# A change to a kernel

A Trainium2 kernel in raw Bass. Each change is traced through the code before it is run; then its result is given, and at the end why.

## The inputs

The reference program's inputs, by name, type and shape:

~~~text
x: float32 [4, 1024, 256]
ctx_768: float32 [4, 77, 192]
mask_BxS2_bk0: bool [4, 77]
L0_xattn_ln_x_g: float32 [192]
L0_xattn_ln_x_b: float32 [192]
L0_xattn_ln_l_g: float32 [256]
L0_xattn_ln_l_b: float32 [256]
L0_xattn_qn_g: float32 [64]
L0_xattn_kn_g: float32 [64]
L0_xattn_Wq: float32 [256, 256]
L0_xattn_Wkv: float32 [512, 192]
L0_xattn_Wlkv: float32 [512, 256]
L0_xattn_Wo: float32 [256, 256]
L0_xattn_bo: float32 [256]
L0_ffn_gate_w: float32 [64, 256]
L0_ffn_gate_bias: float32 [64]
L0_ffn_w_gate: float32 [64, 256, 128]
L0_ffn_w_up: float32 [64, 256, 128]
L0_ffn_w_down: float32 [64, 128, 256]
~~~

## The kernel

This version passes the check below. Parts that the changes do not touch are left out, as marked.

~~~python
from contextlib import ExitStack
import numpy as np
import concourse.bass as bass
from concourse import mybir
F32 = mybir.dt.float32
F32R = mybir.dt.float32r
BF16 = mybir.dt.bfloat16
U32 = mybir.dt.uint32
I32 = mybir.dt.int32
U8 = mybir.dt.uint8
ALU = mybir.AluOpType
ACT = mybir.ActivationFunctionType
AX = mybir.AxisListType
P = 128
B, S, D = 4, 1024, 256
NCTX, DCTX = 77, 192
H, DH = 4, 64
TPB = S // P
QT = 4
QW = QT * P
NKT = TPB + 1
NCP = NCTX + 1
NK = S + NCP
STEPS = [(0, 1), (2, 3), (4, 5), (6, 7), (8,)]
VW = DH + 1
E, TOPK, G, TG, CAP = 64, 8, 8, 4, 256
EG = E // G
I = 128
ROUTE_SCALE = 2.5
NTOK = B * S
DUMP = CAP
ROW = D + 1 + E
LN_EPS = 1e-5
RMS_EPS = 1e-8
BIG = 1e30
MAGIC = 0x5F3759DF
SIDE = 3
RING = 8
class Plan:
    def __init__(self, first, second, keys, route0, route1):
        self.tasks = []
        self.units = []
        self.steps = []
        self.blocks = []
        self.first, self.second, self.keys = first, second, keys
        self.route0, self.route1 = route0, route1
        key_tasks = self.key_tasks() if keys else []
        if first:
            self.maxes(1, 0)
            route = self.route_tasks(0)
            if keys:
                self.add("stats")
            for h in range(H):
                mine = self.mix(self.part(route, [0, 16, 24, 31, 31], h),
                                self.part(key_tasks, [0, 2, 12, 23, 28], h))
                if h == 0:
                    mine = [("idle",)] * 14 + mine
                if h + 1 < H:
                    self.block(1, h, self.mix(mine, self.max_tasks(1, h + 1)))
                else:
                    self.block(1, h, mine + (self.max_tasks(0, 0) if second else []))
        else:
            if keys:
                self.add("stats")
            for t in key_tasks:
                self.add(*t)
            if second:
                self.maxes(0, 0)
        route = self.route_tasks(1)
        if route1 == "project":
            route = [t for t in route if t[0] in ("proj", "store")]
        elif route1 == "rest":
            route = [t for t in route if t[0] not in ("proj", "store")]
        if not route1:
            route = []
        if second:
            for h in range(H):
                mine = self.part(route, [0, 14, 25, 31, 31], h)
                self.block(0, h, self.mix(mine, self.max_tasks(0, h + 1) if h + 1 < H else []))
        else:
            for t in route:
                self.add(*t)
    def part(self, tasks, cuts, h):
        n = len(tasks)
        return tasks[n * cuts[h] // cuts[-1]:n * cuts[h + 1] // cuts[-1]]
    def mix(self, a, b):
        out, i, j = [], 0, 0
        while i < len(a) or j < len(b):
            if j >= len(b) or (i < len(a) and i * len(b) <= j * len(a)):
                out.append(a[i])
                i += 1
            else:
                out.append(b[j])
                j += 1
        return out
    def add(self, kind, *args):
        if kind in ("ln_turn", "qk", "v", "q_turn", "k_turn", "max", "max_ctx", "qb", "proj", "hn_turn", "logits",
                    "pos"):
            self.units.append((kind, *args))
        if kind == "scores":
            self.steps.append(args)
            if args[2] == 0:
                self.blocks.append(args[:2])
        self.tasks.append((kind, *args))
    def key_tasks(self):
        out = [("z", 0), ("z", 1), ("ln_turn", 0)]
        behind = []
        for j in range(NKT):
            for t in (("qk", j), ("v", j), ("ln_turn", j + 1)):
                if t[0] == "ln_turn":
                    if j + 2 < NKT:
                        out.append(("z", j + 2))
                    if j + 1 == NKT:
                        continue
                out.append(t)
                for _ in range(2):
                    if behind:
                        out.append(behind.pop(0))
            if j % 2 == 1 or j == NKT - 1:
                pair = j // 2
                behind += [("rs", pair), ("norm", pair), ("hi", pair), ("lo", pair)]
                for k in range(2 * pair, j + 1):
                    if k < TPB:
                        behind.append(("q_turn", k))
                    behind.append(("k_turn", k))
        return out + behind + [("kv_done",)]
    def max_tasks(self, x, h):
        out = [("max", x, h, t, half) for t in range(QT) for half in range(2)]
        return out + [("max_ctx", x, h), ("neg", x, h), ("qb", x, h)]
    def maxes(self, x, h):
        for t in self.max_tasks(x, h):
            self.add(*t)
    def route_tasks(self, x):
        out = [("proj", x, t, h) for t in range(QT) for h in range(H)]
        out += [("store", x), ("hn_scale", x), ("hn", x, 0)]
        for t in range(QT):
            out.append(("hn_turn", x, t))
            if t + 1 < QT:
                out.append(("hn", x, t + 1))
            out.append(("logits", x, t))
        return out + [("gates", x), ("groups", x), ("best", x), ("pos", x), ("slots", x), ("weights", x),
                      ("scatter", x)]
    def block(self, x, h, side):
        side = list(side)
        n = len(STEPS)
        self.add("scores", x, h, 0)
        done = 0
        slots = 2 * n - 1
        at = 0
        for s in range(n):
            for kind in ("scores", "values"):
                if kind == "scores":
                    if s + 1 >= n:
                        continue
                    self.add("scores", x, h, s + 1)
                else:
                    self.add("values", x, h, s)
                at += 1
                upto = len(side) * at // slots
                for t in side[done:upto]:
                    self.add(*t)
                done = upto
        self.add("o_copy", x, h)
def build(nc, a, out):
    with ExitStack() as ctx:
        def sem(name):
            return ctx.enter_context(nc.semaphore(name))
        slot_rows = nc.dram_tensor("slot_rows", [E * CAP, ROW], F32).ap()
        odd_sum = nc.dram_tensor("odd_sum", [NTOK + DUMP, D], F32).ap()
        first_sem = sem("loaded")
        s = {"loaded": first_sem}
        names = ["const_made", "rows_free", "vec_step", "pool_step", "x_loaded", "xres_loaded", "xres_based", "ctx_loaded",
                 "mask_loaded", "mask_made", "stats_done", "z_made", "unit_full", "emptied_act", "emptied_vec",
                 "summed", "normed", "hi_made", "lo_made", "head_copied0", "head_copied1", "head_copied2", "head_copied3", "neg_made", "scores_full", "probs_made",
                 "values_done", "o_copied", "x2_stored", "hn_scaled", "hn_made", "sel_made", "slots_made",
                 "rows_made",
                 *[f"w_loaded{n}" for n in range(RING)], *[f"x_in{n}" for n in range(RING)],
                 "rows_turned", "turned_copied", "gate_up", "silu_made", "h_made", "y_full", "y_made", "add_done"]
        for n in names:
            s[n] = sem(n)
        last = s[names[-1]]
        scattered, added, filled = sem("scattered"), [sem("added_even"), sem("added_odd")], sem("filled")
        def fresh():
            nc.all_engine_barrier(sems_to_clear=range(first_sem.num, last.num + 1))
        with ExitStack() as p1:
            phase1(nc, a, out, slot_rows, odd_sum, s, scattered, filled, fresh, p1)
        with ExitStack() as p2:
            phase2(nc, a, out, slot_rows, odd_sum, s, added, fresh, p2)
def rsqrt(v, link, x, shifted, y, t):
    link(v.tensor_scalar(shifted, x.bitcast(U32), 1, None, ALU.logical_shift_right))
    link(v.tensor_scalar(y.bitcast(I32), shifted, -1.0, float(MAGIC), ALU.mult, ALU.add))
    for _ in range(3):
        link(v.scalar_tensor_tensor(t, y, -0.5, y, ALU.mult, ALU.mult))
        link(v.tensor_tensor(t, t, x, ALU.mult))
        link(v.scalar_tensor_tensor(y, t, 1.5, y, ALU.add, ALU.mult))
def phase1(nc, a, out, slot_rows, odd_sum, s, scattered, filled, fresh, ctx):
    def sb(name, shape, dt=F32):
        return ctx.enter_context(nc.sbuf_tensor(name, shape, dt))
# ... lines 199 to 209 left out
    tri = sb("tri", [P, P], BF16)
    ones = sb("ones_b", [P, P], BF16)
    one_row = sb("one_row", [1, P], F32R)
    slot_base = sb("slot_base", [P, E])
    group_no = sb("group_no", [P, G])
    token_id = sb("token_id", [P, TPB])
    K = sb("K", [P, H, NK], F32R)
    Kb = sb("Kb", [VW, H, NK], F32R)
    Kn = sb("Kn", [P, H, NK], F32R)
    V = sb("V", [P, H, NKT, VW])
    Vn = sb("Vn", [P, H, NKT, VW])
    Q = [sb("Q0", [P, H, QW], F32R), sb("Q1", [P, H, QW], F32R)]
    Q1n = sb("Q1n", [P, H, QW], F32R)
    QL = [sb("QL0", [P, H, QT, VW]), sb("QL1", [P, H, QT, VW])]
# ... lines 224 to 236 left out
    st_v, st_y, st_t, st_r = (sb(n, [P, NKT]) for n in ("st_v", "st_y", "st_t", "st_r"))
    st_i = sb("st_i", [P, NKT], U32)
    ln_s, ln_nb = sb("ln_s", [P, NKT]), sb("ln_nb", [P, NKT])
    z = sb("z", [P, 2, D])
    lnT = sb("lnT", [P, 2, 2, P])
    raw = sb("raw", [P, 4, 2 * H, DH])
    sq = sb("sq", [P, 2, 2 * H, DH])
    NR = 2 * 2 * H
    rs_v, rs_y, rs_t = (sb(n, [P, 2, NR]) for n in ("rs_v", "rs_y", "rs_t"))
    rs_i = sb("rs_i", [P, 2, NR], U32)
    st = sb("st", [P, 2, 2 * H, 2 * DH])
    mp = sb("mp", [P, QT, 3])
    mx = sb("mx", [P, QT])
    bnC, mvC = sb("bnC", [P, QT, 6]), sb("mvC", [P, QT, 2])
    c_v, c_y, c_t, c_nb = (sb(n, [P, QT]) for n in ("c_v", "c_y", "c_t", "c_nb"))
    c_i = sb("c_i", [P, QT], U32)
    rden = sb("rden", [P, 1])
    rows = [sb("rows0", [P, QT, ROW]), sb("rows1", [P, QT, ROW])]
    hnT = sb("hnT", [P, 2, 2, P])
    th = sb("th", [P, QT, E])
    sc, sfc, rep, sel, wsel, key = (sb(n, [P, QT, E]) for n in ("sc", "sfc", "rep", "sel", "wsel", "key"))
    g8 = sb("g8", [P, QT, G, 8])
    gs, gmask, pen = (sb(n, [P, QT, G]) for n in ("gs", "gmask", "pen"))
    gm8, v8, k8, adj = (sb(n, [P, QT, 8]) for n in ("gm8", "v8", "k8", "adj"))
    gi = sb("gi", [P, QT, 8], U32)
    gif = sb("gif", [P, QT, 8])
    geq = sb("geq", [P, QT, G, TG])
    selb = sb("selb", [P, QT, E], BF16)
    carry = sb("carry", [P, QT + 1, E], BF16)
    wden = sb("wden", [P, QT])
    not_full = sb("not_full", [P, 1], I32)
    slot_idx = [sb("slot_idx0", [P, QT, 8], U32), sb("slot_idx1", [P, QT, 8], U32)]
    ps_s = ctx.enter_context(nc.psum_tensor("ps_s", [P, 2, 2, QW], F32))
    ps_o = ctx.enter_context(nc.psum_tensor("ps_o", [P, QW], F32))
    ps_u = ctx.enter_context(nc.psum_tensor("ps_u", [P, SIDE, 512], F32))
    setup(nc, a, out, slot_rows, s, locals())
    main = locals()
    fresh()
    attend(nc, a, out, slot_rows, odd_sum, s, scattered, filled, main, Plan(False, True, True, False, False), -1)
    fresh()
    with nc.Fori(0, B - 1) as b:
        attend(nc, a, out, slot_rows, odd_sum, s, scattered, filled, main, Plan(True, True, True, True, True), b)
        fresh()
    attend(nc, a, out, slot_rows, odd_sum, s, scattered, filled, main, Plan(True, False, False, True, "project"), B - 1)
    fresh()
    not_full = count_full(nc, s, main)
    fresh()
    with nc.If(not_full > 0):
        attend(nc, a, out, slot_rows, odd_sum, s, scattered, filled, main, Plan(False, False, False, False, "rest"), B - 1)
        fresh()
def count_full(nc, s, m):
    counts, few = m["ps_u"][:, 0, 0:E], m["wden"]
    with nc.Block() as block:
        @block.tensor
        def _(pe):
            pe.matmul(counts, m["ones"][:], m["carry"][:, 0, :], start=True, stop=True).then_inc(s["unit_full"], 1)
        @block.vector
        def _(v):
            v.wait_ge(s["unit_full"], 1)
            v.tensor_scalar(m["key"][:, 0, :], counts, float(CAP), None, ALU.is_lt).then_inc(s["vec_step"], 1)
            v.wait_ge(s["vec_step"], 1)
            v.tensor_reduce(few[:, 0:1], m["key"][:, 0, :], AX.X, ALU.add).then_inc(s["vec_step"], 1)
            v.wait_ge(s["vec_step"], 2)
            v.tensor_copy(m["not_full"][:], few[:, 0:1])
    return nc.values_load(m["not_full"][0:1, 0:1], min_val=0, max_val=E)
def setup(nc, a, out, slot_rows, s, m):
    with ExitStack() as ctx:
        empty = m["rows"][0][:, 0:2, :]
        ctx.enter_context(nc.allow_non_contiguous_dma(reason="small constants"))
        with nc.Block() as block:
            LOADS = 11
            @block.sync
            def _(sp):
                for dst, src in ((m["wqkv"], a["wqkv"]), (m["wkvx"], a["wkvx"]), (m["gate"], a["gate"]),
                                 (m["ln_g"], a["ln_g"]), (m["ln_b"], a["ln_b"]), (m["lx_g"], a["lx_g"]),
                                 (m["lx_b"], a["lx_b"])):
                    sp.dma_start(dst[:], src).then_inc(s["loaded"], 16)
                sp.dma_start(m["gate_bias"][:], a["gate_bias"].to_broadcast([P, E])).then_inc(s["loaded"], 16)
                sp.dma_start(m["bo"][:], a["bo"].to_broadcast([P, D])).then_inc(s["loaded"], 16)
                sp.dma_start(m["qk_g"][:], a["qk_g"].to_broadcast([P, 2 * DH])).then_inc(s["loaded"], 16)
                sp.wait_ge(s["const_made"], 2)
                sp.dma_start(m["wo"][0:DH, :, 0:D], a["wo"]).then_inc(s["loaded"], 16)
                sp.wait_ge(s["loaded"], 16 * LOADS)
            @block.gpsimd
            def _(pool):
                n = 0
                def link(ins):
                    nonlocal n
                    n += 1
                    ins.then_inc(s["pool_step"], 1)
                    pool.wait_ge(s["pool_step"], n)
                link(pool.memset(m["wo"][:], 0.0))
                pool.memset(m["wo"][DH:VW, :, D:D + 1], 1.0).then_inc(s["const_made"], 2)
                pool.wait_ge(s["const_made"], 2)
                link(pool.memset(empty, 0.0))
                link(pool.iota(empty[:, :, D:D + 1], pattern=[[P, 2], [0, 1]], base=NTOK, channel_multiplier=1,
                               allow_small_or_imprecise_dtypes=True))
                link(pool.memset(m["ident"][:], 0.0))
                link(pool.affine_select(out=m["ident"][:], in_=m["ident"][:], compare_op=ALU.not_equal, fill=1.0,
                                        base=0, pattern=[[-1, P]], channel_multiplier=1))
                link(pool.memset(m["ones"][:], 1.0))
                link(pool.affine_select(out=m["tri"][:], in_=m["ones"][:], compare_op=ALU.is_gt, fill=0.0,
                                        base=0, pattern=[[1, P]], channel_multiplier=-1))
                link(pool.iota(m["slot_base"][:], pattern=[[CAP, E]], base=1, channel_multiplier=0,
                               allow_small_or_imprecise_dtypes=True))
                link(pool.iota(m["group_no"][:], pattern=[[1, G]], base=0, channel_multiplier=0,
                               allow_small_or_imprecise_dtypes=True))
                link(pool.iota(m["token_id"][:], pattern=[[P, TPB]], base=0, channel_multiplier=1,
                               allow_small_or_imprecise_dtypes=True))
            @block.vector
            def _(v):
                v.memset(m["one_row"][:].bitcast(F32), 1.0)
                v.memset(m["Kb"][DH:VW, :, :].bitcast(F32), 1.0)
                v.memset(m["V"][:], 1.0)
                v.memset(m["Vn"][:], 1.0)
                v.memset(m["mv"][:], 1.0)
                v.memset(m["raw"][:], 1.0)
                v.memset(m["sq"][:], 1.0)
                v.memset(m["carry"][:], 0.0)
                v.memset(m["QL1n"][:], 0.0)
                v.memset(m["rows"][1][:], 0.0)
                v.memset(m["slot_idx"][1][:], 1 << 20)
                v.memset(m["Kn"][:].bitcast(F32), 0.0)
                v.memset(m["K"][:, :, NK - 1:NK].bitcast(F32), 0.0)
                v.memset(m["mask_row"][:].bitcast(F32), -BIG)
                v.wait_ge(s["loaded"], 16 * LOADS)
                for h in range(H):
                    v.scalar_tensor_tensor(m["gam"][:, h, :], m["qk_g"][:, 0:DH], DH ** -0.5,
                                           m["qk_g"][:, DH:2 * DH], ALU.mult, ALU.mult)
def attend(nc, a, out, slot_rows, odd_sum, s, scattered, filled, m, plan, b):
    K, Kb, Kn, V, Vn, Q, Q1n, QL, QL1n = (m[n] for n in ("K", "Kb", "Kn", "V", "Vn", "Q", "Q1n", "QL", "QL1n"))
    ps_s, ps_o, ps_u, probs, oT, qbT = (m[n] for n in ("ps_s", "ps_o", "ps_u", "probs", "oT", "qbT"))
    ident, lnT, z, st, raw, sq = (m[n] for n in ("ident", "lnT", "z", "st", "raw", "sq"))
    xin, xres, rows, hnT = (m[n] for n in ("xin", "xres", "rows", "hnT"))
    QUAD_SCATTERS = 16 * QT * TOPK
    def unit_owner(u):
        return "vec" if u[0] in ("max", "max_ctx", "proj", "pos") else "act"
# ... lines 374 to 380 left out
    def bank(u):
        return ps_u[:, unit_no[u] % SIDE, :]
    def wait_full(eng, u):
        eng.wait_ge(s["unit_full"], unit_no[u] + 1)
    def count_empty(u):
        return sum(unit_owner(w) == unit_owner(u) for w in units[:unit_no[u] + 1])
    def wait_empty(eng, u):
        eng.wait_ge(s["emptied_" + unit_owner(u)], count_empty(u))
    def rows_of(j):
        return P if j < TPB else NCTX
    def q_place(j):
        return (Q[0], QL[0], j) if j < QT else (Q1n, QL1n, j - QT)
    x_dram = a["x"].rearrange("(b t p) d -> b p t d", b=B, p=P)
    out_dram = out[0:NTOK, :].rearrange("(b t p) d -> b p t d", b=B, p=P)
    def of_batch(ap, n):
        return ap[n] if isinstance(n, int) else ap[bass.ds(n, 1)][0]
    with nc.Block() as block:
        @block.sync
        def _(sp):
            if plan.keys:
                sp.dma_start(xin[:], of_batch(x_dram, b + 1)).then_inc(s["x_loaded"], 16)
                sp.dma_start(m["xctx"][:], of_batch(a["ctx"], b + 1)).then_inc(s["ctx_loaded"], 16)
            n_mask = 0
            for use, i, n in ((plan.first, 0, b), (plan.second, 1, b + 1)):
                if use:
                    n_mask += 2
                    sp.dma_start(m["mask_u8"][:, i:i + 1], of_batch(a["mask_col"], n)).then_inc(s["mask_loaded"], 16)
                    sp.dma_start(m["mask_row8"][:, i, :], of_batch(a["mask_row"], n)).then_inc(s["mask_loaded"], 16)
            def load_residual(x):
                sp.dma_start(xres[:], of_batch(x_dram, b)[:, QT * x:QT * x + QT, :]).then_inc(s["xres_loaded"], 16)
            if plan.route0:
                load_residual(0)
            if plan.keys and not plan.first:
                zero = rows[1][:, 0:2, 0:D]
                sp.dma_start(slot_rows.rearrange("(e p t) r -> p e (t r)", p=P, t=2),
                             rows[0][:, 0:2, :].rearrange("p t r -> p (t r)").unsqueeze(1).to_broadcast(
                                 [P, E, 2 * ROW])).then_inc(filled, 16)
                sp.dma_start(out[NTOK:NTOK + DUMP, :].rearrange("(p t) d -> p t d", t=2), zero).then_inc(filled, 16)
                sp.dma_start(odd_sum.rearrange("(p t) d -> p t d", p=P),
                             rows[1][:, 0:1, 0:D].to_broadcast([P, (NTOK + DUMP) // P, D])).then_inc(filled, 16)
            def copy_head(h):
                for dst, src in ((K[:, h, :], Kn[:, h, :]), (Kb[0:DH, h, :], Kn[0:DH, h, :]),
                                 (V[:, h, :, :], Vn[:, h, :, :]), (Q[1][:, h, :], Q1n[:, h, :]),
                                 (QL[1][:, h, :, :], QL1n[:, h, :, :])):
                    sp.dma_start(dst.bitcast(F32), src.bitcast(F32)).then_inc(s[f"head_copied{h}"], 16)
            def keys_made():
                wait_empty(sp, ("k_turn", NKT - 1))
                sp.wait_ge(s["lo_made"], (NKT + 1) // 2)
            stored = 0
            for t in plan.tasks:
                if t[0] == "kv_done":
                    keys_made()
                    if not plan.first:
                        for h in range(H):
                            copy_head(h)
                if t[0] == "o_copy" and t[1] == 1 and plan.second:
                    if t[2] == 0:
                        keys_made()
                    sp.wait_ge(s["values_done"], len(STEPS) * (block_no[t[1:]] + 1))
                    copy_head(t[2])
                if t[0] == "store":
                    stored += 1
                    x = t[1]
                    wait_empty(sp, ("proj", x, QT - 1, H - 1))
                    sp.dma_start(of_batch(out_dram, b)[:, QT * x:QT * x + QT, :], xres[:]).then_inc(s["x2_stored"], 16)
                if t == ("logits", 0, QT - 1):
                    sp.wait_ge(s["x2_stored"], 16)
                    sp.wait_ge(s["hn_made"], QT)
                    load_residual(1)
            if stored:
                sp.wait_ge(s["x2_stored"], 16 * stored)
            if plan.keys and not plan.first:
                sp.wait_ge(filled, 16 * 3)
        @block.gpsimd
        def _(pool):
            n = 0
            def add_bias(x):
                pool.wait_ge(s["xres_loaded"], 16 * (x + 1))
                for j in range(QT):
                    pool.tensor_tensor(xres[:, j, :], xres[:, j, :], m["bo"][:], ALU.add).then_inc(s["xres_based"], 1)
                    pool.wait_ge(s["xres_based"], QT * x + j + 1)
            def scatter(x):
                for q in range(QT):
                    for k in range(TOPK):
                        pool.indirect_dma_start(
                            out=slot_rows, out_offset=bass.IndirectOffsetOnAxis(
                                ap=m["slot_idx"][x][:, q, k:k + 1], axis=0),
                            in_=rows[x][:, q, :], in_offset=None, bounds_check=E * CAP - 1,
                            oob_is_err=False).then_inc(scattered, 16)
            if plan.route0:
                add_bias(0)
                scatter(1)
                pool.wait_ge(scattered, b * (2 * QUAD_SCATTERS) + QUAD_SCATTERS)
                pool.sem_inc(s["rows_free"], 1)
            for t in plan.tasks:
                if t[0] == "scatter" and (t[1] == 0 or not plan.second):
                    n += 1
                    pool.wait_ge(s["slots_made"], n)
                    pool.wait_ge(s["rows_made"], n)
                    pool.wait_ge(s["hn_made"], QT * n)
                    scatter(t[1])
                if t == ("logits", 0, QT - 1):
                    add_bias(1)
        @block.tensor
        def _(pe):
            def free_bank(u):
                if unit_no[u] >= SIDE:
                    wait_empty(pe, units[unit_no[u] - SIDE])
            for t in plan.tasks:
# ... lines 490 to 492 left out
                if kind == "ln_turn":
# ... lines 494 to 496 left out
                    for c in range(2):
                        i = pe.transpose(bank(t)[0:w, c * P:c * P + rj], z[0:rj, j % 2, c * w:(c + 1) * w],
                                         ident[0:rj, 0:rj])
                    i.then_inc(s["unit_full"], 1)
                elif kind in ("qk", "v"):
                    j = t[1]
                    rj = rows_of(j)
                    wait_empty(pe, ("ln_turn", j))
                    w = P if j < TPB else DCTX // 2
                    if kind == "qk":
# ... lines 507 to 509 left out
                    for c in range(2):
# ... lines 511 to 514 left out
                        i = pe.matmul(dst, lnT[0:w, j % 2, c, 0:rj], rhs, start=(c == 0), stop=(c == 1))
                    i.then_inc(s["unit_full"], 1)
                elif kind in ("q_turn", "k_turn"):
                    j = t[1]
# ... lines 519 to 523 left out
                    for h in range(H):
                        i = pe.transpose(bank(t)[:, h * P:h * P + rj], st[0:rj, j % 2, h0 + h, :], ident[0:rj, 0:rj])
                    i.then_inc(s["unit_full"], 1)
                elif kind in ("max", "max_ctx", "qb"):
                    x, h = t[1:3]
                    keys = K if x == 1 else Kn
                    if x == 0:
                        wait_empty(pe, ("k_turn", NKT - 1))
                    if kind == "max":
                        tile, half = t[3:5]
                        i = pe.matmul(bank(t)[:, :], Q[x][:, h, tile * P:(tile + 1) * P],
                                      keys[:, h, half * 512:(half + 1) * 512], start=True, stop=True)
                    elif kind == "max_ctx":
                        pe.wait_ge(s["mask_made"], 4 if plan.first and plan.second else 2)
                        pe.matmul(bank(t)[:, 0:QT * NCP], m["one_row"][:],
                                  m["mask_row"][:, 1 - x, :, :].rearrange("o q k -> o (q k)"), start=True, stop=False,
                                  skip_group_check=True)
                        for tile in range(QT):
                            i = pe.matmul(bank(t)[:, tile * NCP:(tile + 1) * NCP],
                                          Q[x][:, h, tile * P:(tile + 1) * P], keys[:, h, S:NK],
                                          start=False, stop=(tile == QT - 1), skip_group_check=True)
                    else:
                        pe.wait_ge(s["neg_made"], max_no[(x, h)] + 1)
                        for tile in range(QT):
                            i = pe.transpose(bank(t)[0:VW, tile * P:(tile + 1) * P], QL[x][:, h, tile, :], ident[:])
                    i.then_inc(s["unit_full"], 1)
                elif kind == "scores":
                    x, h, st_ = t[1:]
                    n = step_no[t[1:]]
                    wait_empty(pe, ("qb", x, h))
                    if x == 0:
                        pe.wait_ge(s[f"head_copied{h}"], 16 * 5)
                    if n >= 2:
                        pe.wait_ge(s["probs_made"], n - 1)
                    for i_kt, kt in enumerate(STEPS[st_]):
                        rk = rows_of(kt)
                        dst = ps_s[0:rk, n % 2, i_kt, :]
                        pe.matmul(dst, K[:, h, kt * P:kt * P + rk], Q[x][:, h, :], start=True, stop=False)
                        i = pe.matmul(dst, Kb[:, h, kt * P:kt * P + rk], qbT[max_no[(x, h)] % 2][:],
                                      start=False, stop=True)
                    i.then_inc(s["scores_full"], 1)
                elif kind == "values":
                    x, h, st_ = t[1:]
                    n = step_no[t[1:]]
                    pe.wait_ge(s["probs_made"], n + 1)
                    if st_ == 0 and block_no[(x, h)] >= 1:
                        pe.wait_ge(s["o_copied"], block_no[(x, h)])
                    for i_kt, kt in enumerate(STEPS[st_]):
                        rk = rows_of(kt)
                        i = pe.matmul(ps_o[0:VW, :], V[0:rk, h, kt, :], probs[0:rk, n % 2, i_kt, :],
                                      start=(kt == 0), stop=(kt == NKT - 1))
                    i.then_inc(s["values_done"], 1)
                elif kind == "proj":
                    x, tile, h = t[1:]
                    if x == 1:
                        pe.wait_ge(s["o_copied"], H)
                    i = pe.matmul(bank(t)[:, 0:D + 1], oT[x][:, h, tile * P:(tile + 1) * P], m["wo"][:, h, :],
                                  start=True, stop=True)
                    i.then_inc(s["unit_full"], 1)
                elif kind == "hn_turn":
                    x, tile = t[1:]
                    n = [u for u in units if u[0] == "hn_turn"].index(t)
                    pe.wait_ge(s["hn_made"], n + 1)
                    for c in range(2):
                        i = pe.transpose(bank(t)[:, c * P:(c + 1) * P], rows[x][:, tile, c * P:(c + 1) * P], ident[:])
                    i.then_inc(s["unit_full"], 1)
                elif kind == "logits":
                    n = logit_units.index(t)
                    wait_empty(pe, ("hn_turn",) + t[1:])
                    for c in range(2):
                        i = pe.matmul(bank(t)[:, 0:E], hnT[:, n % 2, c, :], m["gate"][:, c, :],
                                      start=(c == 0), stop=(c == 1))
                    i.then_inc(s["unit_full"], 1)
                elif kind == "pos":
                    n = [u for u in units if u[0] == "pos"].index(t)
                    pe.wait_ge(s["sel_made"], n + 1)
                    for tile in range(QT):
                        dst = bank(t)[:, tile * E:(tile + 1) * E]
                        pe.matmul(dst, m["tri"][:], m["selb"][:, tile, :], start=(tile == 0), stop=False,
                                  skip_group_check=True)
                        i = pe.matmul(dst, m["ones"][:], m["carry"][:, tile, :], start=False, stop=(tile == QT - 1),
                                      skip_group_check=True)
                    i.then_inc(s["unit_full"], 1)
        @block.scalar
        def _(act):
            for t in plan.tasks:
                kind = t[0]
                if kind in ("ln_turn", "qk", "v", "q_turn", "k_turn", "qb", "hn_turn", "logits"):
                    wait_full(act, t)
                if kind == "z":
# ... lines 614 to 616 left out
                    if j >= 2:
                        wait_full(act, ("ln_turn", j - 2))
                    src = xin[:, j, :] if j < TPB else m["xctx"][:]
                    act.activation(z[0:rj, j % 2, 0:w], src, ACT.Identity, scale=m["ln_s"][0:rj, j:j + 1],
                                   bias=m["ln_nb"][0:rj, j:j + 1]).then_inc(s["z_made"], 1)
                elif kind == "ln_turn":
                    j = t[1]
                    rj = rows_of(j)
# ... lines 625 to 648 left out
                elif kind == "hi":
# ... lines 650 to 652 left out
                    if pair >= 1:
                        wait_full(act, ("k_turn", 2 * pair - 1))
                    a0 = 2 * (pair % 2)
                    act.activation(st[:, 0:n, :, 0:DH].bitcast(F32R), raw[:, a0:a0 + n, :, :], ACT.Copy)
# ... lines 657 to 670 left out
                elif kind == "qb":
                    x, h = t[1:]
                    n = max_no[(x, h)]
                    if n >= 2:
                        act.wait_ge(s["scores_full"], step_no[blocks[n - 2] + (len(STEPS) - 1,)] + 1)
                    act.activation(qbT[n % 2][:], bank(t)[0:VW, :], ACT.Copy).then_inc(s["emptied_act"], 1)
                elif kind == "scores":
# ... lines 678 to 685 left out
                    else:
                        act.wait_ge(s["mask_made"], 4 if plan.first and plan.second else 2)
                        act.activation(probs[0:NCTX, n % 2, 0, :], ps_s[0:NCTX, n % 2, 0, :], ACT.Exp,
                                       bias=m["mask_bias"][:, 1 - x:2 - x]).then_inc(s["probs_made"], 1)
                elif kind == "o_copy":
                    x, h = t[1:]
                    n = block_no[(x, h)]
                    act.wait_ge(s["values_done"], len(STEPS) * (n + 1))
                    act.activation(oT[x][:, h, :], ps_o[0:VW, :], ACT.Copy).then_inc(s["o_copied"], 1)
                elif kind == "hn":
                    x, tile = t[1:]
# ... lines 697 to 717 left out
        def _(v):
            n_vec = 0
            def link(ins):
                nonlocal n_vec
                n_vec += 1
                ins.then_inc(s["vec_step"], 1)
                v.wait_ge(s["vec_step"], n_vec)
            made = 0
            for use, i in ((plan.first, 0), (plan.second, 1)):
                if use:
                    v.wait_ge(s["mask_loaded"], 64 if plan.first and plan.second else 32)
                    v.tensor_scalar(m["mask_bias"][:, i:i + 1], m["mask_u8"][:, i:i + 1], BIG, -BIG, ALU.mult,
                                    ALU.add).then_inc(s["mask_made"], 1)
# ... lines 731 to 734 left out
            for t in plan.tasks:
# ... lines 736 to 759 left out
                elif kind == "v":
                    j = t[1]
                    wait_empty(v, ("qk", j))
                    at = 2 * H * (j % 2)
                    v.tensor_reduce(m["rs_v"][:, j // 2 % 2, at:at + 2 * H], sq[:, j % 2, :, :], AX.X, ALU.add
# ... lines 765 to 794 left out
                elif kind == "max_ctx":
                    v.tensor_reduce(m["mp"][:, :, 2:3], bank(t)[:, 0:QT * NCP].rearrange("p (q k) -> p q k", q=QT),
                                    AX.X, ALU.max).then_inc(s["emptied_vec"], 1)
                elif kind == "neg":
                    x, h = t[1:]
                    wait_empty(v, ("max_ctx", x, h))
                    link(v.tensor_reduce(m["mx"][:], m["mp"][:], AX.X, ALU.max))
                    v.tensor_scalar(QL[x][:, h, :, DH:VW], m["mx"][:].unsqueeze(2), -1.0, None, ALU.mult
# ... lines 803 to 821 left out
                elif kind == "gates":
# ... lines 823 to 825 left out
                    if x == 1 and plan.route0:
                        v.wait_ge(s["rows_free"], 1)
                    wait_empty(v, ("logits", x, QT - 1))
                    link(v.tensor_scalar(sc[:], th[:], 1.0, 0.5, ALU.add, ALU.mult))
                    link(v.tensor_tensor(sfc[:], sc[:], m["gate_bias"][:].unsqueeze(1).to_broadcast([P, QT, E]),
# ... lines 831 to 864 left out
                        link(v.tensor_tensor(m["carry"][:, q + 1, :], m["carry"][:, q, :], m["selb"][:, q, :],
                                             ALU.add))
                    v.tensor_tensor(m["carry"][:, QT, :], m["carry"][:, QT - 1, :], m["selb"][:, QT - 1, :], ALU.add
                                    ).then_inc(s["sel_made"], 1)
# ... lines 869 to 871 left out
                    link(v.tensor_reduce(m["wden"][:], m["wsel"][:], AX.X, ALU.add))
                    link(v.tensor_scalar(m["wden"][:], m["wden"][:], 1e-20, None, ALU.add))
# ... lines 874 to 890 left out
                elif kind == "slots":
                    x = t[1]
                    key = m["key"]
                    wait_empty(v, ("pos", x))
                    v.wait_ge(s["sel_made"], n_quad)
                    link(v.tensor_copy(m["carry"][:, 0, :], m["carry"][:, QT, :]))
# ... lines 897 to 903 left out
def phase2(nc, a, out, slot_rows, odd_sum, s, added, fresh, ctx):
    def sb(name, shape, dt=F32):
        return ctx.enter_context(nc.sbuf_tensor(name, shape, dt))
    START = RING
# ... lines 908 to 915 left out
    ps_x = ctx.enter_context(nc.psum_tensor("ps_x", [P, 2, 2, CAP], F32))
    ps_g = ctx.enter_context(nc.psum_tensor("ps_g", [P, 2, 2, CAP], F32))
    ps_y = ctx.enter_context(nc.psum_tensor("ps_y", [P, 2, 2, D], F32))
    rows_dram = slot_rows.rearrange("(e p t) r -> e p t r", p=P, t=2)
    PASSES = E // RING - 1
    def steps(eng, first, step):
        with eng.Fori(0, PASSES) as it:
            for r in range(RING):
                step(first + r, it)
        for c in range(first + RING * PASSES, E):
            step(c, 0)
    def at(c, it, n=0, k=1):
        return k * (c + n) + (it * (k * RING) if not isinstance(it, int) else 0)
    with nc.Block() as block:
        @block.sync
        def _(sp):
            def load(c, it):
                r = c % RING
                e = at(c, it)
                sp.dma_start(w[:, r, :], a["wexp"][e] if isinstance(e, int) else a["wexp"][bass.ds(e, 1)][0]
                             ).then_inc(s[f"w_loaded{r}"], 16)
                sp.dma_start(xr[:, r, :, :], rows_dram[e] if isinstance(e, int) else rows_dram[bass.ds(e, 1)][0]
                             ).then_inc(s[f"x_in{r}"], 16)
            def reload(c, it):
                sp.wait_ge(s["y_full"], at(c, it, 1 - RING + START))
                sp.wait_ge(s["y_made"], at(c, it, 1 - RING + START))
                load(c, it)
            for c in range(RING):
                load(c, 0)
            steps(sp, RING, reload)
        @block.tensor
        def _(pe):
            def turn(c, it):
                pe.wait_ge(s[f"x_in{c % RING}"], 16 * (c // RING + 1) + (it * 16 if not isinstance(it, int) else 0))
                pe.wait_ge(s["turned_copied"], at(c, it, START - 1))
                for k in range(2):
                    for t in range(2):
                        i = pe.transpose(ps_x[:, c % 2, k, t * P:(t + 1) * P],
                                         xr[:, c % RING, t, k * P:(k + 1) * P], ident[:])
                i.then_inc(s["rows_turned"], 1)
            def gate_up(c, it):
                pe.wait_ge(s[f"w_loaded{c % RING}"], 16 * (c // RING + 1) + (it * 16 if not isinstance(it, int) else 0))
                pe.wait_ge(s["turned_copied"], at(c, it, START + 1))
                pe.wait_ge(s["h_made"], at(c, it, START - 1))
                for part in range(2):
                    for k in range(2):
                        o = (2 * part + k) * I
                        i = pe.matmul(ps_g[:, c % 2, part, :], w[:, c % RING, o:o + I], xT[:, c % 2, k, :],
                                      start=(k == 0), stop=(k == 1))
                i.then_inc(s["gate_up"], 1)
            def down(c, it):
                pe.wait_ge(s["h_made"], at(c, it, START + 1))
                pe.wait_ge(s["y_made"], at(c, it, START - 1))
                for t in range(2):
                    i = pe.matmul(ps_y[:, c % 2, t, :], hid[:, c % 2, t * P:(t + 1) * P],
                                  w[:, c % RING, 4 * I:4 * I + D], start=True, stop=True)
                i.then_inc(s["y_full"], 1)
            pe.sem_inc(s["gate_up"], START)
            pe.sem_inc(s["y_full"], START)
            pe.wait_ge(s["const_made"], 1)
            turn(0, 0)
            turn(1, 0)
            gate_up(0, 0)
            def step(c, it):
                if c < E - 1:
                    turn(c + 1, it)
                gate_up(c, it)
                down(c - 1, it)
            steps(pe, 1, step)
            down(E - 1, 0)
        @block.scalar
        def _(act):
            def copy(c, it):
                act.wait_ge(s["rows_turned"], at(c, it, 1))
                act.wait_ge(s["gate_up"], at(c, it, START - 1))
                act.activation(xT[:, c % 2, :, :], ps_x[:, c % 2, :, :], ACT.Copy).then_inc(s["turned_copied"], 1)
            def gate(c, it):
                act.wait_ge(s["gate_up"], at(c, it, START + 1))
                act.wait_ge(s["h_made"], at(c, it, START - 1))
                act.activation(silu[:, c % 2, :], ps_g[:, c % 2, 0, :], ACT.Silu).then_inc(s["silu_made"], 1)
            act.sem_inc(s["turned_copied"], START)
            copy(0, 0)
            copy(1, 0)
            gate(0, 0)
            def step(c, it):
                if c < E - 1:
                    copy(c + 1, it)
                gate(c, it)
            steps(act, 1, step)
        @block.vector
        def _(v):
            def hidden(c, it):
                v.wait_ge(s["silu_made"], at(c, it, 1))
                v.wait_ge(s["y_full"], at(c, it, START - 1))
                v.tensor_tensor(hid[:, c % 2, :], silu[:, c % 2, :], ps_g[:, c % 2, 1, :], ALU.mult
                                ).then_inc(s["h_made"], 1)
            def weigh(c, it):
                r = c % RING
                v.wait_ge(s["y_full"], at(c, it, START + 1))
                v.wait_ge(s["add_done"], at(c, it, START - RING + 1))
                for t in range(2):
                    col = at(c, it, D + 1)
                    v.tensor_scalar(y[:, r, t, :], ps_y[:, c % 2, t, :],
                                    xr[:, r, t, col:col + 1] if isinstance(col, int) else xr[:, r, t, bass.ds(col, 1)],
                                    None, ALU.mult)
                v.tensor_copy(ids[:, r, :].unsqueeze(2), xr[:, r, :, D:D + 1]).then_inc(s["y_made"], 1)
            v.sem_inc(s["h_made"], START)
            v.sem_inc(s["y_made"], START)
            hidden(0, 0)
            def step(c, it):
                hidden(c, it)
                weigh(c - 1, it)
            steps(v, 1, step)
            weigh(E - 1, 0)
        @block.gpsimd
        def _(pool):
            def add(c, it):
                r = c % RING
                for t in range(2):
                    pool.indirect_dma_start(
                        out=(out, odd_sum)[c % 2], out_offset=bass.IndirectOffsetOnAxis(ap=ids[:, r, t:t + 1], axis=0),
                        in_=y[:, r, t, :], in_offset=None, bounds_check=NTOK + DUMP - 1, oob_is_err=True,
                        compute_op=ALU.add).then_inc(added[c % 2], 16)
            def step(c, it):
                pool.wait_ge(s["y_made"], at(c, it, START + 1))
                pool.wait_ge(added[c % 2], 32 * (c // 2) + (it * (16 * RING) if not isinstance(it, int) else 0))
                pool.sem_inc(s["add_done"], 1)
                add(c, it)
            pool.memset(ident[:], 0.0).then_inc(s["pool_step"], 1)
            pool.wait_ge(s["pool_step"], 1)
            pool.affine_select(out=ident[:], in_=ident[:], compare_op=ALU.not_equal, fill=1.0,
                               base=0, pattern=[[-1, P]], channel_multiplier=1).then_inc(s["const_made"], 1)
            pool.sem_inc(s["add_done"], START)
            for c in range(2):
                pool.wait_ge(s["y_made"], at(c, 0, START + 1))
                add(c, 0)
            steps(pool, 2, step)
            for parity in range(2):
                pool.wait_ge(added[parity], 16 * E)
    fresh()
    join(nc, out, odd_sum, s, ctx)
def join(nc, out, odd_sum, s, ctx):
    PARTS, BUFS, T = 8, 4, NTOK // P // 8
    even = ctx.enter_context(nc.sbuf_tensor("even_rows", [P, BUFS, T, D], F32))
    odd = ctx.enter_context(nc.sbuf_tensor("odd_rows", [P, BUFS, T, D], F32))
# ... lines 1061 to 1064 left out
        def _(sp):
            for n in range(PARTS):
                if n >= BUFS:
                    sp.wait_ge(s[f"w_loaded{n % BUFS}"], 16 * (n // BUFS))
                sp.dma_start(even[:, n % BUFS, :, :], out_v[n]).then_inc(s[f"x_in{n % BUFS}"], 16)
                sp.dma_start(odd[:, n % BUFS, :, :], odd_v[n]).then_inc(s[f"x_in{n % BUFS}"], 16)
        @block.vector
        def _(v):
            for n in range(PARTS):
                v.wait_ge(s[f"x_in{n % BUFS}"], 32 * (n // BUFS + 1))
                v.tensor_tensor(even[:, n % BUFS, :, :], even[:, n % BUFS, :, :], odd[:, n % BUFS, :, :], ALU.add
                                ).then_inc(s["y_made"], 1)
        @block.scalar
        def _(act):
            for n in range(PARTS):
                act.wait_ge(s["y_made"], n + 1)
                act.dma_start(out_v[n], even[:, n % BUFS, :, :]).then_inc(s[f"w_loaded{n % BUFS}"], 16)
            for n in range(BUFS):
                act.wait_ge(s[f"w_loaded{n}"], 16 * (PARTS // BUFS))
def kernel(x, ctx_768, mask_BxS2_bk0, L0_xattn_ln_x_g, L0_xattn_ln_x_b, L0_xattn_ln_l_g, L0_xattn_ln_l_b,
# ... lines 1085 to 1088 left out
    def chunks(wt, rows):
        return wt.reshape(-1, rows, wt.shape[-1]).transpose(1, 0, 2)
# ... lines 1091 to 1114 left out
    for name, value in data.items():
        arrays[f"in_{name}"] = np.ascontiguousarray(value)
        aps[name] = nc.dram_tensor(f"in_{name}", value.shape, mybir.dt.from_np(value.dtype),
                                   kind="ExternalInput").ap()
    out = nc.dram_tensor("out_rows", (NTOK + DUMP, D), F32, kind="ExternalOutput").ap()
# ... lines 1120 to 1123 left out
~~~

## The check

Each version is built for the chip and then run in the instruction-level simulator with its race detector on. The run must end, and the outputs must be finite and agree with the reference within bounds. A version can fail by a data race, a semaphore race, a deadlock, NaN or inf, wrong values, a read of memory that it has not written, or a refusal by the build. The simulator fills memory that was never written with NaN and refuses most reads of bytes that still belong to an earlier tile.

## Change 1, to the kernel above

~~~diff
--- before.py
+++ after.py
@@ -36,6 +36,11 @@
 MAGIC = 0x5F3759DF
 SIDE = 3
 RING = 8
+COST = {"idle": 8.0, "z": 0.3, "ln_turn": 0.8, "qk": 1.4, "v": 0.9, "rs": 2.6, "norm": 1.8, "hi": 2.0, "lo": 2.2,
+        "q_turn": 0.7, "k_turn": 0.7, "kv_done": 0.0, "max": 0.7, "max_ctx": 0.9, "neg": 0.5, "qb": 0.6,
+        "proj": 1.0, "store": 0.0, "hn_scale": 2.6, "hn": 0.4, "hn_turn": 0.6, "logits": 0.6, "gates": 3.8,
+        "groups": 3.2, "best": 3.5, "pos": 0.8, "slots": 2.0, "weights": 2.5, "scatter": 0.0}
+IDLE = 8.0
 class Plan:
     def __init__(self, first, second, keys, route0, route1):
         self.tasks = []
@@ -45,51 +50,67 @@
         self.first, self.second, self.keys = first, second, keys
         self.route0, self.route1 = route0, route1
         key_tasks = self.key_tasks() if keys else []
+        route = self.route_tasks(1) if route1 else []
         if first:
             self.maxes(1, 0)
-            route = self.route_tasks(0)
             if keys:
                 self.add("stats")
+            pinned = [self.max_tasks(1, h) for h in range(1, H)] + [self.max_tasks(0, 0) if second else []]
+            if second:
+                sides = self.spread(self.mix(self.route_tasks(0), key_tasks), pinned, IDLE)
+            else:
+                sides = self.last_sides(route)
+                route = sides.pop()
             for h in range(H):
-                mine = self.mix(self.part(route, [0, 16, 24, 31, 31], h),
-                                self.part(key_tasks, [0, 2, 12, 23, 28], h))
-                if h == 0:
-                    mine = [("idle",)] * 14 + mine
-                if h + 1 < H:
-                    self.block(1, h, self.mix(mine, self.max_tasks(1, h + 1)))
+                if h == H - 1 and second:
+                    self.block(1, h, sides[h] + pinned[h])
                 else:
-                    self.block(1, h, mine + (self.max_tasks(0, 0) if second else []))
+                    self.block(1, h, self.mix(sides[h], pinned[h]))
         else:
-            if keys:
-                self.add("stats")
-            for t in key_tasks:
+            for t in [("stats",)] + key_tasks:
                 self.add(*t)
-            if second:
-                self.maxes(0, 0)
-        route = self.route_tasks(1)
-        if route1 == "project":
-            route = [t for t in route if t[0] in ("proj", "store")]
-        elif route1 == "rest":
-            route = [t for t in route if t[0] not in ("proj", "store")]
-        if not route1:
-            route = []
+            self.maxes(0, 0)
         if second:
+            pinned = [self.max_tasks(0, h) for h in range(1, H)] + [[]]
+            sides = self.spread(route, pinned, 0.0)
             for h in range(H):
-                mine = self.part(route, [0, 14, 25, 31, 31], h)
-                self.block(0, h, self.mix(mine, self.max_tasks(0, h + 1) if h + 1 < H else []))
+                self.block(0, h, self.mix(sides[h], pinned[h]))
         else:
             for t in route:
                 self.add(*t)
-    def part(self, tasks, cuts, h):
-        n = len(tasks)
-        return tasks[n * cuts[h] // cuts[-1]:n * cuts[h + 1] // cuts[-1]]
+    def last_sides(self, route1):
+        route0 = self.route_tasks(0)
+        proj = [[t for t in route1 if t[0] == "proj" and t[3] == h] for h in range(H)]
+        cut = [i for i, t in enumerate(route0) if t[0] == "hn_scale"][0]
+        cut2 = route0.index(("logits", 0, QT - 1)) + 1
+        rest = route0[cut2:]
+        n = len(rest) // 2
+        return [route0[:cut], route0[cut:cut2], self.mix(proj[0] + proj[1], rest[:n]), self.mix(proj[2], rest[n:]),
+                proj[3] + [t for t in route1 if t[0] != "proj"]]
+    def cost(self, tasks):
+        return sum(COST[t[0]] for t in tasks)
+    def spread(self, tasks, pinned, first_idle):
+        share = (self.cost(tasks) + sum(self.cost(p) for p in pinned) + first_idle) / len(pinned)
+        out, i = [], 0
+        for n, p in enumerate(pinned):
+            room = share - self.cost(p) - (first_idle if n == 0 else 0.0)
+            mine = [("idle", first_idle)] if n == 0 and first_idle else []
+            while i < len(tasks) and (room > 0 or n == len(pinned) - 1):
+                room -= self.cost(tasks[i:i + 1])
+                mine.append(tasks[i])
+                i += 1
+            out.append(mine)
+        return out
     def mix(self, a, b):
-        out, i, j = [], 0, 0
+        out, i, j, done_a, done_b = [], 0, 0, 0.0, 0.0
+        all_a, all_b = max(self.cost(a), 0.1), max(self.cost(b), 0.1)
         while i < len(a) or j < len(b):
-            if j >= len(b) or (i < len(a) and i * len(b) <= j * len(a)):
+            if j >= len(b) or (i < len(a) and done_a / all_a <= done_b / all_b):
+                done_a += self.cost(a[i:i + 1])
                 out.append(a[i])
                 i += 1
             else:
+                done_b += self.cost(b[j:j + 1])
                 out.append(b[j])
                 j += 1
         return out
@@ -144,9 +165,9 @@
         side = list(side)
         n = len(STEPS)
         self.add("scores", x, h, 0)
-        done = 0
         slots = 2 * n - 1
         at = 0
+        whole, done = self.cost(side), 0.0
         for s in range(n):
             for kind in ("scores", "values"):
                 if kind == "scores":
@@ -156,10 +177,9 @@
                 else:
                     self.add("values", x, h, s)
                 at += 1
-                upto = len(side) * at // slots
-                for t in side[done:upto]:
-                    self.add(*t)
-                done = upto
+                while side and (at == slots or done < whole * at / slots):
+                    done += self.cost(side[:1])
+                    self.add(*side.pop(0))
         self.add("o_copy", x, h)
 def build(nc, a, out):
     with ExitStack() as ctx:
@@ -264,7 +284,6 @@
     selb = sb("selb", [P, QT, E], BF16)
     carry = sb("carry", [P, QT + 1, E], BF16)
     wden = sb("wden", [P, QT])
-    not_full = sb("not_full", [P, 1], I32)
     slot_idx = [sb("slot_idx0", [P, QT, 8], U32), sb("slot_idx1", [P, QT, 8], U32)]
     ps_s = ctx.enter_context(nc.psum_tensor("ps_s", [P, 2, 2, QW], F32))
     ps_o = ctx.enter_context(nc.psum_tensor("ps_o", [P, QW], F32))
@@ -277,28 +296,8 @@
     with nc.Fori(0, B - 1) as b:
         attend(nc, a, out, slot_rows, odd_sum, s, scattered, filled, main, Plan(True, True, True, True, True), b)
         fresh()
-    attend(nc, a, out, slot_rows, odd_sum, s, scattered, filled, main, Plan(True, False, False, True, "project"), B - 1)
+    attend(nc, a, out, slot_rows, odd_sum, s, scattered, filled, main, Plan(True, False, False, True, True), B - 1)
     fresh()
-    not_full = count_full(nc, s, main)
-    fresh()
-    with nc.If(not_full > 0):
-        attend(nc, a, out, slot_rows, odd_sum, s, scattered, filled, main, Plan(False, False, False, False, "rest"), B - 1)
-        fresh()
-def count_full(nc, s, m):
-    counts, few = m["ps_u"][:, 0, 0:E], m["wden"]
-    with nc.Block() as block:
-        @block.tensor
-        def _(pe):
-            pe.matmul(counts, m["ones"][:], m["carry"][:, 0, :], start=True, stop=True).then_inc(s["unit_full"], 1)
-        @block.vector
-        def _(v):
-            v.wait_ge(s["unit_full"], 1)
-            v.tensor_scalar(m["key"][:, 0, :], counts, float(CAP), None, ALU.is_lt).then_inc(s["vec_step"], 1)
-            v.wait_ge(s["vec_step"], 1)
-            v.tensor_reduce(few[:, 0:1], m["key"][:, 0, :], AX.X, ALU.add).then_inc(s["vec_step"], 1)
-            v.wait_ge(s["vec_step"], 2)
-            v.tensor_copy(m["not_full"][:], few[:, 0:1])
-    return nc.values_load(m["not_full"][0:1, 0:1], min_val=0, max_val=E)
 def setup(nc, a, out, slot_rows, s, m):
     with ExitStack() as ctx:
         empty = m["rows"][0][:, 0:2, :]
@@ -576,7 +575,7 @@
                 elif kind == "proj":
                     x, tile, h = t[1:]
                     if x == 1:
-                        pe.wait_ge(s["o_copied"], H)
+                        pe.wait_ge(s["o_copied"], h + 1)
                     i = pe.matmul(bank(t)[:, 0:D + 1], oT[x][:, h, tile * P:(tile + 1) * P], m["wo"][:, h, :],
                                   start=True, stop=True)
                     i.then_inc(s["unit_full"], 1)
~~~

### Trace

1. Diff hunks, in order.
   - `COST`, `IDLE`: build-time weights only.
   - `Plan.__init__`: side tasks are spread by cost; the last plan uses `last_sides`; the "project"/"rest" filters go.
   - `part` is replaced by `last_sides`, `cost`, `spread`; `mix` is weighted by cost.
   - `block`: flushes side tasks by cost.
   - `not_full` (4 bytes per partition), `count_full` and the `If` are removed; the last `attend` uses `Plan(True, False, False, True, True)`.
   - `proj` on PE: `wait_ge(o_copied, H)` becomes `h + 1`, read of `oT[1]`.

2. Are all tasks still emitted? In `block`, `at` rises 4 times for scores and 5 for values, so it ends at 9 = `slots`; at 9 the `while side and (at == slots ...)` empties the list. `spread` empties into the last block through `n == len(pinned) - 1`. `mix` takes from whichever list is left. With an empty list, `max(..., 0.1)` avoids division by zero, and `j >= len(b)` or `i < len(a)` picks the other. Every kind passed to `cost` has an entry: `stats`, `scores`, `values` and `o_copy` never reach it. Nothing is lost or doubled.

3. First plan, `Plan(False, True, True, False, False)`: `route` is `[]`; tasks are stats, keys, `maxes(0, 0)`, then four blocks with `max_tasks(0, h+1)`. The order of keys and maxima matches the old one. `("idle", 8.0)` appears only when `first_idle` is nonzero; no printed handler matches "idle", so the longer tuple has no printed reader.

4. Middle plan: do qb tasks still precede their scores? `pinned[h]` is `max_tasks(1, h+1)` inside block h, and is flushed before `scores(1, h+1, 0)`. For h = 3 it is `sides[3] + pinned[3]`, so `max(0, 0)` follows `kv_done`. `qb` with n = h+1 waits for the scores of block n-2, which is already past. `max_no`, `step_no` and `block_no` are built in unseen lines from lists whose relative order is unchanged.

5. Middle plan, SP queue. Route 0 was cut so that 37*16//31 = 19 tasks (16 proj, store, hn_scale, first hn) were in block 0. Now they are mixed with the keys, so `store` may fall after `o_copy(1, 0)`. There SP runs `keys_made()`, which waits for the last `k_turn` and all `lo`, in later blocks. Can the keys wait on that store? The chain behind it is `x2_stored`, then `load_residual(1)`, then Pool's `add_bias(1)`, then `xres_based`. The printed waits of the key tasks, maxima, scores and values for x = 1 name none of these. Route 0 uses the residual loaded before the task loop. The users of the second residual behind that bias add are `proj(1, ...)`, `store(1)` and `hn(1, ...)`, all in the second half. So SP is late, but every wait it holds is met by first-half compute.

6. Does SP then block the second half? Its remaining entries are `copy_head(0..3)` after `values_done` of 5, 10, 15, 20, the store after `proj(0,3,3)`, and the load after `hn_made >= 4`. All are satisfied by first-half tasks, so `head_copied{h} >= 80` is reached and `scores(0, h)` runs. Pool's `add_bias(1)` precedes `scatter(0)` on its queue; Pool stalls until the load lands, and nothing in the first half waits for `scatter(0)`. No cycle.

7. Does a later `store` read overwritten `xres`? `load_residual(1)` still follows it on SP and waits `x2_stored >= 16` and `hn_made >= QT`. Projection sums for x = 1 need the bias added to the new load; Vector's wait on `xres_based` lies in unseen lines. The overwrite by DMA is ordered by the printed waits.

8. Bank rotation. `free_bank` waits for the unit three back, and `count_empty` counts same-owner units in list order. ACT and Vector walk the same `plan.tasks`, so counts stay in list order under any mix. Key buffers (`z`, `lnT`, `raw`, `sq`) keep their relative key order, and route buffers are separate names. K of head h is overwritten only after `values_done` of block (1, h), the last PE reader of that head for x = 1; `Kn` and `Q1n` are distinct from `K` and `Q[1]`.

9. `o_copied >= h + 1`. When `first`, blocks run (1,0)..(1,3) first, so ACT's o_copy of head h is increment h+1, on the activation itself. Middle plan: for h = 3 the wait is 4. Last plan: `proj[0] + proj[1]` sit in block 2 (counts 1, 2), `proj[2]` in block 3 (3), `proj[3]` in the tail (4). Each copy precedes in ACT order, so neither an early read of `oT[1]` nor a wait on the future.

10. Last plan, residual. `sides[0]` holds proj(0) and store; `sides[1]` ends with `logits(0, 3)`; x = 1 projections start in block 2. SP stores, loads, and Pool adds bias before the Vector sums. Projections are now head-major: does `store(1)` still wait for the last? It waits for `("proj", 1, 3, 3)`, the last of `proj[3]`. Head 0 of each tile still precedes heads 1 to 3 of that tile. `if stored` waits for 32, two stores.

11. Last plan, route buffers shared by x = 0 and x = 1. `rest` is 7 tasks split 3 and 4: gates, groups, best, then pos, slots, weights, scatter. All precede `hn_scale(1)` in the tail. Could ACT write `th` for x = 1 while Vector's gates(0) read it? `logits(1)` follow `hn(1)`, which needs Vector's scale; Vector runs that after gates(0). The ACT wait on `hn_scaled` is in unseen lines. `selb` and `carry`: `slots(0)` waits for `pos(0)` emptied before best(1) writes again.

12. `rows[1]` and `slot_idx[1]` in the last attend: Pool issues the preceding batch's `scatter(1)` and waits 3*2Q + Q = 7Q; three iterations gave 6Q plus this Q. Then `rows_free` rises and gates(1) waits for it since `route0` is true. The guard of `hn(1)` on ACT is unseen; the middle plan has the same flags `route0` and `x == 1`. Pool's `n` goes 1, 2 and `hn_made` to 8, matching eight hn tasks.

13. Removed waits: `count_full` had its own `unit_full` and `vec_step` waits, plus two barriers and the optional attend. None of them names `scattered` in a wait. Before, the x = 1 rest ran only if some expert count was under CAP; now it always runs, and rows past capacity are, as designed, sent outside `bounds_check` (the index lines are unseen).

14. Does phase 2 read `slot_rows` before `scatter(1)` lands? No printed wait on `scattered` follows; a Block exit and `fresh()` stand between. The Trainium skill's page on DMA says that only a completion semaphore shows that data has landed. Whether Block exit drains the queue is not shown. The earlier version had this edge for `scatter(0)` too, with no printed wait. This stays open as a risk, not a finding.

15. Weighing: no cycle, bad count or unguarded access follows from printed lines. The riskiest new access is the early read of `oT[1]` by `proj`, closed by `wait_ge(s["o_copied"], h + 1)` with blocks in head order. Remaining doubt is the unseen ACT guards and the scatter tail. A pass is expected.

Verdict before the run: it passes the check (chance of passing: 83 in 100).

### Result

The version passed the check.

## Why change 1 passed

A near version deadlocked:

~~~text
DeadlockException: Deadlock detected!
simulate(): machine quiescent with 44 timeline(s) still parked — deadlock:
  core 0 I-1001: parked on SemWait { wait: SyncWait { sync_type: semaphore, id: 114, ant_name: Some("emptied_act"), wait_mode: sem_ge_imm, wait_value: Some(2), wait_reg: None }, receive_overhead_ns: 7 }
  core 0 I-1278: parked on SemWait { wait: SyncWait { sync_type: semaphore, id: 96, ant_name: Some("barrier_Pool_Activation_PE_DVE_SP_gather"), wait_mode: sem_ge_imm, wait_value: Some(4), wait_reg: None }, receive_overhead_ns: 8 }
[cut]
~~~

From that version to this one:

~~~diff
--- before.py
+++ after.py
@@ -68,8 +68,7 @@
                     self.block(1, h, self.mix(sides[h], pinned[h]))
         else:
-            for t in key_tasks:
+            for t in [("stats",)] + key_tasks:
                 self.add(*t)
-            if second:
-                self.maxes(0, 0)
+            self.maxes(0, 0)
         if second:
             pinned = [self.max_tasks(0, h) for h in range(1, H)] + [[]]
~~~

The near version broke in the branch without first-half blocks. The change folds `if keys: self.add("stats")` into `for t in [("stats",)] + key_tasks:`. For `Plan(False, True, True, False, False)` that list is the only source of the `stats` task.

The near version has plain `for t in key_tasks:`. Its first attend therefore starts with `z` and no statistics. Activation's `z` reads `ln_s` and `ln_nb`; its wait is in left-out lines, likely on `stats_done`. Without `z`, the first `ln_turn` and `qk` units are never emptied.

The message fits. The units begin `ln_turn` 0, `qk` 0, both emptied by Activation, so `wait_empty(v, ("qk", j))` for j = 0 is `emptied_act` >= 2, the value on which I-1001 is parked. I-1001 is likely that Vector wait. I-1278 sits in the barrier gather, short of 4.

The rule comes from the code and the message: every wait on a semaphore that `fresh()` clears needs its producer in the same plan. Dropping `if second:` is inert, because the only plan entering that branch has `second` true. Early projection holds because `o_copied` rises once per head, in block order, under `wait_ge(s["o_copied"], h + 1)`.

The trace in hindsight. Step 3 comes nearest to the deciding point: it lists "stats, keys, `maxes(0, 0)`" for the first plan, but never asks what waits on `stats`, and step 15 names the `oT[1]` read as riskiest instead. Step 9 closes that read correctly.

Step 6 is false in "Its remaining entries are": the SP queue also holds `store` for x = 1, which waits for `("proj", 1, 3, 3)` in the second half; it follows all four head copies, so no cycle arises.

Steps 4, 7, 11, 12 and 13 lean on left-out lines. The pass settles, for the simulator, the late SP queue of step 5 and the unseen guards; step 14's scatter tail raised no race there, which proves nothing about a chip.

To carry over. When a task list is rebuilt for several plan variants, check for each variant that every producer task, such as `stats`, is still emitted before the tasks that consume its result.
